# Rebalancing the attention loop between ScalarE and VectorE: attention-output evacuation, the second half of the query stack, and the waits that follow them

A Trainium2 kernel in raw Bass, reviewed for correctness before it was run.

## The reference

~~~python
import numpy as np
import jax
import jax.numpy as jnp
def _softmax(x, axis=-1):
    return jax.nn.softmax(x, axis=axis)
def _gelu(x):
    return jax.nn.gelu(x, approximate=True)
def _silu(x):
    return jax.nn.silu(x)
def _sigmoid(x):
    return jax.nn.sigmoid(x)
def _layernorm(x, axis=-1, eps=1e-05):
    m = jnp.mean(x, axis=axis, keepdims=True)
    v = jnp.var(x, axis=axis, keepdims=True)
    return (x - m) / jnp.sqrt(v + eps)
def _scatter_add(tgt, idx, src, axis=0):
    return tgt.at[idx].add(src)
def _segment_sum(src, seg, n):
    return jax.ops.segment_sum(src, seg, n)
kernel_name = 'mk_prb_d1_jaxref_r8_b8db9f'
def setup_inputs(seed: int=0):
    np.random.seed(seed)
    _w = jnp.asarray
    def _L0_attn_setup():
        import jax, jax.numpy as jnp
        import numpy as np
        WIDTH = 256
        NUM_HEADS = 16
        HEAD_DIM = WIDTH // NUM_HEADS
        ROPE_DIMS = HEAD_DIM // 2
        WINDOW = 64
        ROPE_BASE = 10000.0
        NEG_INF = -1000000000.0
        def apply_rope(x, dims, offset=0, base=ROPE_BASE):
            L = x.shape[2]
            half = dims // 2
            pos = (offset + jnp.arange(L)).astype(x.dtype)
            inv_freq = jnp.exp(-jnp.log(jnp.asarray(base, x.dtype)) * (jnp.arange(0, dims, 2).astype(x.dtype) / dims))
            theta = pos[:, None] * inv_freq[None, :]
            cos = jnp.cos(theta)[None, None]
            sin = jnp.sin(theta)[None, None]
            x1 = x[..., :half]
            x2 = x[..., half:dims]
            rest = x[..., dims:]
            rx1 = x1 * cos - x2 * sin
            rx2 = x1 * sin + x2 * cos
            return jnp.concatenate([rx1, rx2, rest], axis=-1)
        key = jax.random.key(seed)
        ks = jax.random.split(key, 6)
        B, L, D, hd = (2, 256, WIDTH, HEAD_DIM)
        x = jax.random.normal(ks[0], (B, L, D), dtype=jnp.float32)
        Wq = jax.random.normal(ks[1], (D, D), dtype=jnp.float32) * 0.02
        Wk = jax.random.normal(ks[2], (D, hd), dtype=jnp.float32) * 0.02
        Wv = jax.random.normal(ks[3], (D, hd), dtype=jnp.float32) * 0.02
        Wo = jax.random.normal(ks[4], (D, D), dtype=jnp.float32) * 0.02
        bo = jax.random.normal(ks[5], (D,), dtype=jnp.float32) * 0.02
        return {'x': x, 'Wq': Wq, 'Wk': Wk, 'Wv': Wv, 'Wo': Wo, 'bo': bo}
    _L0_attn_in = _L0_attn_setup()
    def _L0_ffn_setup():
        import jax, jax.numpy as jnp
        import numpy as np
        B, T, D = (2, 128, 256)
        E, F, K = (64, 64, 4)
        S, HS = (2, 64 * 4)
        key = jax.random.key(seed)
        ks = jax.random.split(key, 9)
        s = 0.02
        f32 = jnp.float32
        return {'x': jax.random.normal(ks[0], (B, T, D), f32), 'router_w': jax.random.normal(ks[1], (D, E), f32) * s, 'router_bias': jnp.zeros((E,), f32), 'wg': jax.random.normal(ks[2], (E, D, F), f32) * s, 'wu': jax.random.normal(ks[3], (E, D, F), f32) * s, 'wd': jax.random.normal(ks[4], (E, F, D), f32) * s, 'swg': jax.random.normal(ks[5], (S, D, HS), f32) * s, 'swu': jax.random.normal(ks[6], (S, D, HS), f32) * s, 'swd': jax.random.normal(ks[7], (S, HS, D), f32) * s}
    _L0_ffn_in = _L0_ffn_setup()
    _d = {'L0_attn_x': _L0_attn_in['x'], 'L0_attn_Wq': _L0_attn_in['Wq'], 'L0_attn_Wk': _L0_attn_in['Wk'], 'L0_attn_Wv': _L0_attn_in['Wv'], 'L0_attn_Wo': _L0_attn_in['Wo'], 'L0_attn_bo': _L0_attn_in['bo'], 'L0_ffn_router_w': _L0_ffn_in['router_w'], 'L0_ffn_router_bias': _L0_ffn_in['router_bias'], 'L0_ffn_wg': _L0_ffn_in['wg'], 'L0_ffn_wu': _L0_ffn_in['wu'], 'L0_ffn_wd': _L0_ffn_in['wd'], 'L0_ffn_swg': _L0_ffn_in['swg'], 'L0_ffn_swu': _L0_ffn_in['swu'], 'L0_ffn_swd': _L0_ffn_in['swd']}
    _x0 = _d['L0_attn_x']
    _d['L0_attn_x'] = jax.random.normal(jax.random.fold_in(jax.random.key(seed), 1), (4, 512, 256), dtype=_x0.dtype)
    del _x0
    return _d
def reference(L0_attn_x, L0_attn_Wq, L0_attn_Wk, L0_attn_Wv, L0_attn_Wo, L0_attn_bo, L0_ffn_router_w, L0_ffn_router_bias, L0_ffn_wg, L0_ffn_wu, L0_ffn_wd, L0_ffn_swg, L0_ffn_swu, L0_ffn_swd):
    def _L0_attn_ref(x, Wq, Wk, Wv, Wo, bo):
        import jax, jax.numpy as jnp
        import numpy as np
        WIDTH = 256
        NUM_HEADS = 16
        HEAD_DIM = WIDTH // NUM_HEADS
        ROPE_DIMS = HEAD_DIM // 2
        WINDOW = 64
        ROPE_BASE = 10000.0
        NEG_INF = -1000000000.0
        def apply_rope(x, dims, offset=0, base=ROPE_BASE):
            L = x.shape[2]
            half = dims // 2
            pos = (offset + jnp.arange(L)).astype(x.dtype)
            inv_freq = jnp.exp(-jnp.log(jnp.asarray(base, x.dtype)) * (jnp.arange(0, dims, 2).astype(x.dtype) / dims))
            theta = pos[:, None] * inv_freq[None, :]
            cos = jnp.cos(theta)[None, None]
            sin = jnp.sin(theta)[None, None]
            x1 = x[..., :half]
            x2 = x[..., half:dims]
            rest = x[..., dims:]
            rx1 = x1 * cos - x2 * sin
            rx2 = x1 * sin + x2 * cos
            return jnp.concatenate([rx1, rx2, rest], axis=-1)
        B, L, D = x.shape
        H, hd = (NUM_HEADS, HEAD_DIM)
        scale = hd ** (-0.5)
        q = (x @ Wq).reshape(B, L, H, hd).transpose(0, 2, 1, 3)
        k = (x @ Wk).reshape(B, L, 1, hd).transpose(0, 2, 1, 3)
        v = (x @ Wv).reshape(B, L, 1, hd).transpose(0, 2, 1, 3)
        q = apply_rope(q, ROPE_DIMS)
        k = apply_rope(k, ROPE_DIMS)
        i = jnp.arange(L)[:, None]
        j = jnp.arange(L)[None, :]
        allowed = (i - j >= 0) & (i - j < WINDOW)
        mask = jnp.where(allowed, 0.0, NEG_INF).astype(x.dtype)
        scores = jnp.einsum('bhqd,bkd->bhqk', q, k[:, 0]) * scale
        scores = scores + mask[None, None]
        attn = jax.nn.softmax(scores, axis=-1)
        out = jnp.einsum('bhqk,bkd->bhqd', attn, v[:, 0])
        out = out.transpose(0, 2, 1, 3).reshape(B, L, D)
        return out @ Wo + bo
    def _L0_ffn_ref(x, router_w, router_bias, wg, wu, wd, swg, swu, swd):
        import jax, jax.numpy as jnp
        import numpy as np
        B, T, D = (2, 128, 256)
        E, F, K = (64, 64, 4)
        S, HS = (2, 64 * 4)
        b, t, d = x.shape
        flat = x.reshape(b * t, d)
        n = flat.shape[0]
        logits = flat @ router_w
        scores = jax.nn.softmax(logits, axis=-1)
        _, topk_idx = jax.lax.top_k(logits + router_bias, K)
        topk_scores = jnp.take_along_axis(scores, topk_idx, axis=-1)
        topk_scores = topk_scores / topk_scores.sum(axis=-1, keepdims=True)
        comb = jnp.zeros((n, E), dtype=flat.dtype).at[jnp.arange(n)[:, None], topk_idx].set(topk_scores)
        g = jax.nn.silu(jnp.einsum('nd,edf->nef', flat, wg))
        u = jnp.einsum('nd,edf->nef', flat, wu)
        routed = jnp.einsum('ne,nef,efd->nd', comb, g * u, wd)
        sg = jax.nn.silu(jnp.einsum('nd,sdh->nsh', flat, swg))
        su = jnp.einsum('nd,sdh->nsh', flat, swu)
        shared = jnp.einsum('nsh,shd->nd', sg * su, swd)
        return (routed + shared).reshape(b, t, d)
    x = L0_attn_x
    xn = _layernorm(x, axis=-1)
    x = x + _L0_attn_ref(xn, L0_attn_Wq, L0_attn_Wk, L0_attn_Wv, L0_attn_Wo, L0_attn_bo) + _L0_ffn_ref(xn, L0_ffn_router_w, L0_ffn_router_bias, L0_ffn_wg, L0_ffn_wu, L0_ffn_wd, L0_ffn_swg, L0_ffn_swu, L0_ffn_swd)
    return x
_drawn_inputs = setup_inputs
def setup_inputs(seed=0):
    import zlib
    import numpy as np
    out = dict(_drawn_inputs(seed))
    spreads = {'L0_ffn_router_bias': (0.0, 0.8)}
    factors = {'L0_attn_Wq': 8.0,
     'L0_attn_Wk': 8.0,
     'L0_attn_Wv': 3.671,
     'L0_attn_Wo': 3.648,
     'L0_attn_bo': 45.002,
     'L0_ffn_router_w': 8.0,
     'L0_ffn_wg': 8.0,
     'L0_ffn_wu': 8.0,
     'L0_ffn_wd': 8.0,
     'L0_ffn_swg': 8.0,
     'L0_ffn_swu': 8.0,
     'L0_ffn_swd': 8.0}
    for name, (base, spread) in spreads.items():
        noise = np.random.default_rng([zlib.crc32(name.encode()), seed]).standard_normal(out[name].shape)
        drawn = base * np.exp(spread * noise) if base else spread * noise
        out[name] = jnp.asarray(drawn.astype(out[name].dtype))
    for name, factor in factors.items():
        out[name] = (out[name] * factor).astype(out[name].dtype)
    return out
~~~

## The kernel before

This version passed the check below.

Parts that the change does not touch are left out, as marked.

~~~python
import itertools
from contextlib import ExitStack
import numpy as np
import concourse.bass as bass
from concourse import mybir
B, L, D = 4, 512, 256
H, HD = 16, 16
ROT = HD // 4
WINDOW = 64
ROPE_BASE = 10000.0
MASKED = -1.0e9
E, F, TOPK = 64, 64, 4
S, HS = 2, 256
P = 128
NT = B * L // P
TPB = L // P
NC = D // P
QB = P // WINDOW
NBLK = NT * TOPK + E - 1
GS = 4
NGRP = -(-NBLK // GS)
NQK = (H + 1) * HD
NPROJ = NQK + HD + E
FC = S * HS // P
QPARTS = (0, 0, 0, 1, 1, 2)
KPARTS = (0, 1, 2, 0, 1, 0)
SROWS = len(QPARTS) * HD
MROWS = 2
QROWS = 16
EDGE = QROWS - 1
NQG = P // QROWS
NEAR = WINDOW + EDGE
KROWS = SROWS + MROWS + 2 * EDGE
GT = 4
WE = 2 * NC * F
EPS = 1e-5
LIFT = 2.0 ** 14
BEYOND, TAKEN = 3.0e38, -3.0e38
def layout_constants():
# ... lines 40 to 44 left out
    f32 = {
# ... lines 46 to 48 left out
        "ends": np.tile(P * np.arange(E), (P, 1)),
        "row": P * part[:, None],
    }
    b16 = {
# ... lines 53 to 55 left out
        "ramp": np.tile(np.arange(P), (P, 1)),
# ... lines 57 to 62 left out
    sees = np.tile(sees.reshape(2 * EDGE, 1, QROWS), (1, NQG * H, 1)).reshape(2 * EDGE, NQG * H * QROWS)
# ... lines 64 to 76 left out
        picks[m * NQG + np.arange(NQG), np.arange(NQG)] = 1.0
    edge_rows = np.ascontiguousarray(np.concatenate([sees] + edges + [picks.reshape(2 * EDGE, NQG * P)], 1))
    pack = lambda d: ({n: a.shape[1] for n, a in d.items()}, np.concatenate([np.asarray(a, np.float32) for a in d.values()], 1))
    w32, a32 = pack(f32)
    w16, a16 = pack(b16)
    to_b16 = lambda a: ((a.view(np.uint32) + 0x8000) >> 16).astype(np.uint16)
    return (w32, a32), (w16, to_b16(a16)), to_b16(edge_rows)
SEMAPHORES = (
    "x0 x1 x2 x3 edges picks c32 router wproj c16 bias scattered wsh wshd wo v1_0 v1_1 v1_2 v1_3 placed0 placed1 bo base_stored0 base_stored1 "
    "w0 w1 w2 w3 w4 w5 w6 w7 wdn0 wdn1 wdn2 wdn3 wdn4 wdn5 wdn6 wdn7 acc0 acc1 acc2 acc3 xrow0 xrow1 xrow2 xrow3 xrow4 xrow5 xrow6 xrow7 y0 y1 out "
    "x_T kvr proj q_T k_T by_query max_T by_key weighted o_T a_T shared projected g_T up down "
    "totals ranked expert_row attended "
    "root normed_act xT_out logit proj_q kv_out expo q_part q_out exp aT th gT_out silu y_out "
    "stats moments var scaled rs normed biased route member totals_read rank_read slots rows "
    "q_left diag wslice shifted gate k_out k_near o_out max mpart max_out rden a_tok ah hs h y_out_dve gT_dve expert_read with_x with_bo based sum "
    "v_fill fill prep roped k_split weights down_weights "
).split() + [f"fetched{T}" for T in range(NT - 1)] + [f"last_fetched{k}" for k in range(TOPK)]
def columns(t, widths):
    r, o = {}, 0
    for n, w in widths.items():
        r[n] = t[:, o:o + w]
        o += w
    return r
class Region:
    def __init__(self, t):
        self.t, self.o = t, 0
    def take(self, n, dt=mybir.dt.float32):
# ... lines 104 to 109 left out
def build(nc, x, Wq, Wk, Wv, Wo, bo, router_w, router_bias, wg, wu, wd, swg, swu, swd, c32, c16, edges, w32, w16, out):
    f32, bf16, f16 = mybir.dt.float32, mybir.dt.bfloat16, mybir.dt.float16
    i32, u32 = mybir.dt.int32, mybir.dt.uint32
    ALU, ACT, AX = mybir.AluOpType, mybir.ActivationFunctionType, mybir.AxisListType
    ctx = ExitStack()
    s = {n: ctx.enter_context(nc.semaphore("s_" + n)) for n in SEMAPHORES}
    def sb(name, shape, dt=f32):
        return ctx.enter_context(nc.sbuf_tensor(name, shape, dt))
    def in_steps(v, *dims):
        return bass.AP(v.tensor, v.offset, [list(v.ap[0])] + [list(d) for d in dims])
    psum = ctx.enter_context(nc.psum_tensor("bank", [P, 8 * 512], f32))
# ... lines 121 to 133 left out
    base_d = nc.dram_tensor("base_d", (NT, P, D), f32, kind="Internal").ap()
    xs_d = nc.dram_tensor("xs_d", (NT * P * TOPK, D), f32, kind="Internal").ap()
    y_d = nc.dram_tensor("y_d", (NBLK * P, D), f32, kind="Internal").ap()
# ... lines 137 to 151 left out
    EG = 8
    GW = EG * WE
# ... lines 154 to 159 left out
    VW = 2 * HD
# ... lines 161 to 171 left out
    SCORES_AT = ar.o // D
    NQ = 3
# ... lines 174 to 199 left out
    NX, NW = 8, 4
# ... lines 201 to 205 left out
    OTHER_DOWN = NT * TOPK // GS + 1
# ... lines 207 to 213 left out
    PICKS_AT = NT - 2
    aTb = yb[1][:, 0, :].rearrange("p (c n) -> p c n", c=NC)
    ob = [yb[1][:, 1 + i, :] for i in range(2)]
    XB = NT * TOPK
# ... lines 218 to 220 left out
    GN = GT * P
# ... lines 222 to 224 left out
    LATE_AT = af.o // D + E - 1
    acc = af.take(NT * D).rearrange("p (t d) -> p t d", t=NT)
    ACC_AT = af.o // D + E - 1
# ... lines 228 to 234 left out
    PER_T = QB * 2
    LOADS = {"wproj": 3 * 16, "wsh": 2 * S * 16, "wo": 4 * 16, "w": 2 * NC * 16, "wdn": 2 * 16}
    XT = lambda T: (T + 1) * PER_T
    last_fill = 1 + 2 + 2
    NHID = NT // GT * FC
# ... lines 240 to 249 left out
    FETCH_FIRST = 4
    SUM_FIRST = (10, 11, 12)
    FIRST = 10
    ROUTE = ((1, 1, 1), (1, 0, 1))
    route_at = lambda T: ROUTE[T] if T < len(ROUTE) else (0, 0, 2 - T % 2 if T < 12 else 1)
    EXPERT_ROW, EXPONENTS, BIAS_AT = 13, 4, 18
    SCATTERED_AT = lambda T: 6 if T in (NT - 4, NT - 3) else 4
    NORM = ((0,), (1,), (2, 3))
    on_act = lambda T: T % TPB >= TPB // 2
    ready = lambda T: (s["normed_act" if on_act(T) else "normed"], T // TPB * (TPB // 2) + T % (TPB // 2) + 1)
    AHEAD = (2,)
    LATE_TILES = (((3,), (), (4, 5), (6,)), ((7,), (), (), (8,))) + tuple(((), (), (t,), ()) for t in range(9, NT))
    late_tile = lambda T, i: LATE_TILES[T][i] if T < len(LATE_TILES) else ()
    proj_bank = lambda T: bank[5 if T in (4, 6) else 7]
    KVR = P
    KV_AT = 2
    kvr_of = lambda T: psum[:, KV_AT * 512 + T * KVR:KV_AT * 512 + (T + 1) * KVR]
    kvr_of_tiles = lambda lo, hi: psum[:, KV_AT * 512 + lo * KVR:KV_AT * 512 + hi * KVR].rearrange("p (t n) -> p t n", n=KVR)
    BUSY = 18
    in_group = lambda G: range(G * GS, min((G + 1) * GS, NBLK))
    up_bank_of = lambda G: bank[1 + G % 2]
    y_banks = lambda G: ((bank[3], bank[5]), (bank[6], bank[7]))[G % 2]
    turn_bank = lambda b: bank[4 * (b % 2)]
    turned = lambda b: (s["gT_dve"] if b % 2 == 0 else s["gT_out"], b // 2 + 1)
    turns_of = lambda G: [[b for b in range(4 * G + 6 + 2 * k, 4 * G + 8 + 2 * k) if b < XB] for k in range(2)]
    stack_bank = lambda T: bank[4 if T else 7]
    def tensor(pe):
        small_reader = []
        wide_reader = []
        def wide_free():
            if wide_reader:
                sem, n = wide_reader[-1]
                pe.wait_ge(sem, n)
        def small_free():
            if small_reader:
                sem, n = small_reader[-1]
                pe.wait_ge(sem, n)
        def transpose_x(T):
            b, t = divmod(T, TPB)
            if T == 0:
                pe.wait_ge(s["c32"], 16)
            sem, n = ready(T)
            pe.wait_ge(sem, n)
            if T >= 2:
                pe.wait_ge(s["xT_out"], T - 1)
            pe.transpose(bank[T % 2][:, 0:P], x_n[b][:, t, 0::NC], ident)
            pe.transpose(bank[T % 2][:, P:2 * P], x_n[b][:, t, 1::NC], ident).then_inc(s["x_T"], 1)
        def keys_and_logits(T):
            if T == 0:
                pe.wait_ge(s["router"], 16)
                pe.wait_ge(s["wproj"], LOADS["wproj"])
            pe.wait_ge(s["xT_out"], T + 1)
            for c in range(NC):
                ins = pe.matmul(kvr_of(T)[:, 0:2 * HD + E], xnT[:, c, T * P:(T + 1) * P], wproj[:, c, H * HD:],
                                start=c == 0, stop=c == NC - 1)
            ins.then_inc(s["kvr"], 1)
        def kvr_read():
            pe.wait_ge(s["biased"], 2)
            pe.wait_ge(s["logit"], 2)
            pe.wait_ge(s["kv_out"], B)
        def busy():
            pe.wait_ge(s["fill"], 1)
# ... lines 312 to 314 left out
        def project(T):
# ... lines 316 to 320 left out
            elif T == 6:
                pe.wait_ge(s["proj_q"], 5)
            for c in range(NC):
                ins = pe.matmul(proj_bank(T)[:, 0:H * HD], xnT[:, c, T * P:(T + 1) * P], wproj[:, c, 0:H * HD],
                                start=c == 0, stop=c == NC - 1)
            ins.then_inc(s["proj"], 1)
        def stack(T, i):
            if T == 0 and i == 0:
                pe.wait_ge(s["c16"], 16)
                pe.wait_ge(s["fill"], 1 + 2)
            if i == 0:
                pe.wait_ge(s["q_left"], 2 * T + 2)
            if T == 0 and i == 0:
                wide_free()
                wide_reader.append((s["q_out"], 2))
            if T == 1 and i == 0:
                kvr_read()
            if T or i:
                pe.wait_ge(s["q_out"], 2 * T + i)
            o = stack_bank(T)[:, :].bitcast(bf16).rearrange("p (h n) -> p h n", n=P)
            for h in range(8):
                ins = pe.transpose(o[0:SROWS + MROWS, h, :], qrow[T % 2][:, 8 * i + h, :], identb)
            ins.then_inc(s["q_T"], 1)
        def stack_k(T):
            pe.wait_ge(s["k_split"], T // TPB + 1)
            small_free()
            pe.transpose(small16[0:SROWS + MROWS, 0:P], ktok[:, T, :], identb).then_inc(s["k_T"], 1)
            small_reader.append((s["k_out"], T + 1))
        def maxima(T, w):
            if w == 0:
                pe.wait_ge(s["k_near"], T + 1)
                pe.wait_ge(s["q_out"], 2 * T + 2)
            if T == 0 and w == 0:
                pe.wait_ge(s["edges"], 3 * 16)
            for e in range(2):
                n = PER_T * T + 2 * w + e
                if n >= 2:
                    pe.wait_ge(s["max"], n - 1)
                for i in range(4):
                    u, g = 4 * w + 2 * e + i // 2, i % 2
                    at = u % 4 * QROWS + 1
                    ins = pe.matmul(bank[e][:, i * NEAR:(i + 1) * NEAR],
                                    qS[0:KROWS, T % NQ, u, 8 * g:8 * g + 8, :].rearrange("p h q -> p (h q)"),
                                    kN[0:KROWS, near_of(T), u, at:at + NEAR], start=True, stop=True)
                ins.then_inc(s["by_query"], 1)
        def place(T):
            pe.wait_ge(s["mpart"], 2 * T + 2)
            small_free()
            maxima_of = negmax[T % 2].rearrange("p m n -> p (m n)")
            if T < NT - 1:
                pe.transpose(small16[0:MROWS * H, 0:P], maxima_of, identb).then_inc(s["max_T"], 1)
            else:
                for g in range(2):
# ... lines 374 to 376 left out
        def scores(T, w, e):
            n = PER_T * T + 2 * w + e
            if w == 0 and e == 0:
                pe.wait_ge(s[f"placed{T % 2}"], (T // 2 + 1) * MROWS * 16)
            if n == 0:
                pe.wait_ge(s["rank_read"], 2)
            if n >= 2:
                pe.wait_ge(s["exp"], n - 1)
            for i in range(2):
                u = 4 * w + 2 * e + i
                ins = pe.matmul(bank[2 + e][:, i * 256:(i + 1) * 256], kN[0:KROWS, near_of(T), u, :],
                                qS[0:KROWS, T % NQ, u, :, :].rearrange("p h q -> p (h q)"), start=True, stop=True)
            ins.then_inc(s["by_key"], 1)
        def last_scores(w):
            T = NT - 1
            for e in range(2):
                pe.wait_ge(s["exp"], PER_T * T + 2 * w + e - 1)
                for i in range(2):
                    u = 4 * w + 2 * e + i
# ... lines 396 to 398 left out
        def last_maxima(w):
            if w == 0:
                pe.wait_ge(s["max_out"], NT)
                pe.wait_ge(s["picks"], 16)
            for e in range(2):
                for i in range(2):
                    u = 4 * w + 2 * e + i
                    ins = pe.matmul(bank[2 + e][:, i * 256:(i + 1) * 256], picks[:, u, :], last_negmaxT[0:MROWS * NQG, :],
                                    start=False, stop=i == 1, skip_group_check=True)
                ins.then_inc(s["by_key"], 1)
        def weigh(T, w):
            n = QB * T + w
            pe.wait_ge(s["exp"], 2 * n + 2)
            if w == 1:
                v = v0[:, T, :]
            else:
                v = v1[:, T, :]
                if T % TPB == 0:
                    pe.wait_ge(s[f"v1_{T // TPB}"], 32)
                if T:
                    pe.wait_ge(s["o_out"], T)
                else:
                    pe.wait_ge(s["proj_q"], 2 * TPB - 1)
                    pe.wait_ge(s["kv_out"], B)
            by_head = probs[n % 2].rearrange("p (u h q) -> p u h q", u=4, h=H)
            for j in range(4):
                ins = pe.matmul(bank[5][32 * j:32 * j + 32, w * 256:(w + 1) * 256], v,
                                by_head[:, :, 4 * j:4 * j + 4, :].rearrange("p u h q -> p u (h q)"), start=True, stop=True)
            ins.then_inc(s["weighted"], 1)
        def tokens(T):
            pe.wait_ge(s["o_out"], T + 1)
            small_free()
            for g in range(4):
                ins = pe.transpose(small_bank[:, g * P:(g + 1) * P], oT[:, g, :], ident)
            ins.then_inc(s["o_T"], 1)
            small_reader.append((s["a_tok"], T + 1))
        def attention(T):
            pe.wait_ge(s["a_tok"], T + 1)
            for c in range(NC):
                ins = pe.transpose(small_bank[:, c * P:(c + 1) * P], a_tok[:, c * P:(c + 1) * P], ident)
            ins.then_inc(s["a_T"], 1)
            small_reader.append((s["aT"], T + 1))
        def project_out(T):
            if T == 0:
                pe.wait_ge(s["wo"], LOADS["wo"])
            pe.wait_ge(s["aT"], T + 1)
            wide_free()
            for c in range(NC):
# ... lines 447 to 458 left out
        def rank(i):
            pe.wait_ge(s["biased"], 1)
            pe.wait_ge(s["logit"], 1)
            pe.wait_ge(s["kv_out"], 2)
            pe.wait_ge(s["member"], i + 1)
            here = member[:, 8 * i:8 * i + 8, :]
# ... lines 465 to 470 left out
        def expert_row():
            pe.wait_ge(s["diag"], 1)
            wide_free()
            pe.matmul(bank[7][:, 0:P], onesf, diag, start=True, stop=True).then_inc(s["expert_row"], 1)
            wide_reader.append((s["expert_read"], 1))
        def hidden(i, half):
            g, k = divmod(i, FC)
            ex, f0 = divmod(k * P, HS)
            if half == 0:
                if i == 0:
                    pe.wait_ge(s["wsh"], LOADS["wsh"])
                if i == 2:
                    pe.wait_ge(s["y_out"], 2 * NGRP - 2)
                    pe.wait_ge(s["y_out_dve"], 2)
                if i >= 3:
                    pe.wait_ge(s["hs"], i - 2)
            for c in range(NC):
                ins = pe.matmul((gate_bank(i), up_bank(i))[half], wsh[:, c, half, ex, f0:f0 + P],
# ... lines 489 to 491 left out
        def shared():
            for kind, i in shared_units():
# ... lines 494 to 497 left out
                else:
# ... lines 499 to 501 left out
                    if T >= 2:
                        pe.wait_ge(s["based"], T - 1)
                    pe.wait_ge(s["hs"], (T // GT + 1) * FC)
                    for k in range(FC):
                        ins = pe.matmul(shared_bank(T), hs[T // GT % 2][:, k, t * P:(t + 1) * P], wshd[:, k, :], start=k == 0,
                                        stop=k == FC - 1)
                    ins.then_inc(s["projected"], 1)
        def turn(b):
            pe.wait_ge(s[f"xrow{b % NX}"], (b // NX + 1) * 16)
            if b >= 2:
                sem, n = turned(b - 2)
                pe.wait_ge(sem, n)
            elif b == 0:
                pe.wait_ge(s["max"], XT(NT - 1))
            else:
                pe.wait_ge(s["q_out"], 2 * NT)
            o = turn_bank(b)
            for c in range(NC):
                ins = pe.transpose(o[:, c * P:(c + 1) * P], xrow[b % NX][:, c::NC], ident)
            ins.then_inc(s["g_T"], 1)
        def turns(lo, hi):
            for b in range(lo, hi):
                turn(b)
        block_reg = [[ctx.enter_context(pe.register(f"block{n}_{i}")) for i in range(GS)] for n in range(2)]
        def find(G):
            if G == 0:
                pe.wait_ge(s["wslice"], 1)
            pe.load(block_reg[G % 2], wslice[0:1, 2, G * GS:(G + 1) * GS])
        def up(i):
            G, j = divmod(i, GS)
            if i == GS:
                pe.wait_ge(s["exp"], XT(NT - 1))
            if i < XB:
                sem, n = turned(i)
                pe.wait_ge(sem, n)
            pe.wait_ge(s["weights"], i + 1)
            o = pe.snap(block_reg[G % 2][j], min_val=0, max_val=(XB - 1) * D)
            for c in range(NC):
                ins = pe.matmul(up_bank_of(G)[:, j * P:(j + 1) * P], wcur[i % NW][:, c * 2 * F:(c + 1) * 2 * F],
                                x_half[c][:, bass.ds(o, P)], start=c == 0, stop=c == NC - 1)
            ins.then_inc(s["up"], 1)
        def ups(G):
            for i in in_group(G):
                up(i)
        def down(G):
            if G == 0:
                pe.wait_ge(s["o_out"], NT)
                pe.wait_ge(s["exp"], XT(NT - 1))
            if G == 1:
                pe.wait_ge(s["aT"], NT)
                pe.wait_ge(s["with_x"], NT)
            pe.wait_ge(s["h"], G + 1)
            pe.wait_ge(s["down_weights"], in_group(G).stop)
            if G >= 2:
                pe.wait_ge(s["y_out"], 2 * (G - 1))
            for i in in_group(G):
                j = i % GS
                for half, o in enumerate(y_banks(G)):
                    rows64 = slice(half * F, (half + 1) * F)
# ... lines 561 to 646 left out
        for G in range(1, NGRP + 1):
# ... lines 648 to 662 left out
            for b in turns_of(G)[1]:
                turn(b)
        pe.wait_ge(s["with_x"], NT)
        shared()
    def scalar(act):
        act.dma_start(cf[:, :], c32).then_inc(s["c32"], 16)
        act.dma_start(wproj[:, :, NQK + HD:], rows(router_w)).then_inc(s["router"], 16)
        def root(n):
            ts = slice(NORM[n][0] * TPB, (NORM[n][-1] + 1) * TPB)
            act.wait_ge(s["var"], n + 1)
            act.activation(newt[:, ts], var[:, ts], ACT.Sqrt).then_inc(s["root"], 1)
        def normalize(T):
            b, t = divmod(T, TPB)
            n = min(b, 2)
            act.wait_ge(s["scaled"], 2 * n + 2)
            act.activation(x_n[b][:, t, :], x_in[b][:, t, :], ACT.Identity, bias=newt[:, T:T + 1],
                           scale=rstd[:, T:T + 1]).then_inc(s["normed_act"], 1)
        def copy_xT(T):
            act.wait_ge(s["x_T"], T + 1)
            act.activation(xnT[:, :, T * P:(T + 1) * P], bank[T % 2][:, 0:D].rearrange("p (c n) -> p c n", c=NC),
                           ACT.Copy).then_inc(s["xT_out"], 1)
        def copy_q(T):
            act.wait_ge(s["proj"], T + 1)
            act.activation(qkv[:, T, 0:H * HD], proj_bank(T)[:, 0:H * HD], ACT.Copy, scale=0.5).then_inc(s["proj_q"], 1)
        def copy_kv(b):
            ts = slice(b * TPB, (b + 1) * TPB)
            act.wait_ge(s["kvr"], ts.stop)
            act.activation(qkv[:, ts, H * HD:NQK + HD], kvr_of_tiles(ts.start, ts.stop)[:, :, 0:2 * HD], ACT.Copy,
                           scale=0.5).then_inc(s["kv_out"], 1)
        def copy_logits(i):
            act.wait_ge(s["biased"], i + 1)
            act.activation(logit[:, 8 * i:8 * i + 8, :], kvr_of_tiles(8 * i, 8 * i + 8)[:, :, 2 * HD:2 * HD + E],
                           ACT.Copy).then_inc(s["logit"], 1)
        def cast(T, part):
            q, qt = qk[:, T, 0:H, :], qtok[T % 2]
            n, first = QPARTS.count(part), QPARTS.index(part)
            if part == 0:
                if T >= 2:
                    act.wait_ge(s["q_T"], 2 * (T - 2) + 2)
                act.wait_ge(s["roped"], T + 1)
            else:
                act.wait_ge(s["q_left"], 2 * T + 1)
            source = q if part == 0 else rest
            act.activation(qt[:, :, first:first + n, :], source.unsqueeze(2).to_broadcast([P, H, n, HD]),
                           ACT.Copy).then_inc(s["q_part"], 1)
        def stack(T, i):
            act.wait_ge(s["q_T"], 2 * T + i + 1)
            if T >= NQ and i == 0:
                act.wait_ge(s["by_key"], XT(T - NQ))
            o = stack_bank(T)[:, :].bitcast(bf16).rearrange("p (h n) -> p h n", n=P)
            act.activation(qS[0:SROWS + MROWS, T % NQ, :, 8 * i:8 * i + 8, :].rearrange("p u h q -> p h u q"),
                           o[0:SROWS + MROWS].rearrange("p h (u q) -> p h u q", u=NQG), ACT.Copy).then_inc(s["q_out"], 1)
        def scores(T, w, e):
            n = QB * T + w
            if n >= 2 and e == 0:
                act.wait_ge(s["weighted"], n - 1)
            act.wait_ge(s["by_key"], 2 * n + e + 1)
            act.activation(probs[n % 2][:, e * 512:(e + 1) * 512], bank[2 + e][:, :], ACT.Exp).then_inc(s["exp"], 1)
        def attention(T):
            act.wait_ge(s["a_T"], T + 1)
            if T:
                act.wait_ge(s["attended"], T)
            act.activation(aTb, small_bank[:, 0:D].rearrange("p (c n) -> p c n", c=NC), ACT.Copy).then_inc(s["aT"], 1)
        def exponents():
            act.wait_ge(s["shifted"], 1)
            act.activation(expo, expo, ACT.Exp).then_inc(s["expo"], 1)
        def shared():
            for i in range(NHID):
                act.wait_ge(s["shared"], i + 1)
                if i >= 2:
                    act.wait_ge(s["ah"], i - 1)
                act.activation(th[i % 2], gate_bank(i), ACT.Tanh, scale=0.5).then_inc(s["th"], 1)
        def turn(b):
            if b == 1:
                act.wait_ge(s["q_left"], 2 * NT)
                act.wait_ge(s["weighted"], QB * (NT - 2))
            elif b == FIRST + 1:
                act.wait_ge(s["k_T"], NT)
                act.wait_ge(s["q_T"], 2 * NT)
                act.wait_ge(s["proj"], NT)
                act.wait_ge(s["weighted"], QB * NT)
            elif b in (SCORES_AT, SCORES_AT + 1):
                act.wait_ge(s["by_key"], XT(NT - 1))
                act.wait_ge(s["a_T"], NT)
                act.wait_ge(s["attended"], NT)
            act.wait_ge(s["g_T"], b + 1)
            act.activation(xall[:, b * D:(b + 1) * D], turn_bank(b)[:, 0:D], ACT.Copy).then_inc(s["gT_out"], 1)
        def silu(G):
            n = len(in_group(G)) * P
            act.wait_ge(s["up"], in_group(G).stop)
            if G:
                act.wait_ge(s["h"], G)
            act.activation(sg[0:F, 0:n], up_bank_of(G)[0:F, 0:n], ACT.Silu).then_inc(s["silu"], 1)
        def copy_y(G):
            n = len(in_group(G))
# ... lines 758 to 763 left out
            for half, o in enumerate(y_banks(G)[0:2 if G < NGRP - 2 else 1]):
                act.activation(yb[G % 2][:, 0:n, half * P:(half + 1) * P], o[:, 0:n * P].rearrange("p (j d) -> p j d", d=P),
                               ACT.Copy).then_inc(s["y_out"], 1)
        act.wait_ge(s["v_fill"], 3)
        act.activation(unread[:, :], v1[:, 0, 0:1], ACT.Sqrt)
# ... lines 769 to 795 left out
                stack(0, 0)
            if T == 14:
                cast(1, 1)
            if T == 15:
                stack(0, 1)
        copy_kv(B - 1)
        copy_logits(0)
        copy_q(AHEAD[0])
        copy_logits(1)
        for T in range(NT):
            for t in late_tile(T, 0):
                copy_q(t)
            if T + 2 < NT:
                cast(T + 2, 0)
            if T + 1 < NT:
                stack(T + 1, 0)
            for t in late_tile(T, 1):
                copy_q(t)
            if T + 2 < NT:
                cast(T + 2, 1)
            for t in late_tile(T, 2):
                copy_q(t)
            if T:
                scores(T - 1, 0, 0)
            if T > 1:
                attention(T - 2)
            if T:
                scores(T - 1, 0, 1)
                scores(T - 1, 1, 0)
                scores(T - 1, 1, 1)
            for t in late_tile(T, 3):
                copy_q(t)
            if T + 1 < NT:
                stack(T + 1, 1)
            if T == 0:
                act.wait_ge(s["c32"], 16)
                act.activation(unread[:, :], ident[:, 0:1], ACT.Exp)
            if T == EXPONENTS:
                exponents()
        scores(NT - 1, 0, 0)
        scores(NT - 1, 0, 1)
        turn(1)
        scores(NT - 1, 1, 0)
        scores(NT - 1, 1, 1)
        turn(3)
        attention(NT - 2)
        turn(5)
# ... lines 843 to 861 left out
    def vector(dve):
# ... lines 863 to 879 left out
        def scale(n):
            ts = slice(NORM[n][0] * TPB, (NORM[n][-1] + 1) * TPB)
            dve.wait_ge(s["root"], n + 1)
            rs(dve.reciprocal(rstd[:, ts], newt[:, ts]))
            rs(dve.tensor_tensor(newt[:, ts], rstd[:, ts], rstd[:, ts], ALU.mult))
# ... lines 885 to 889 left out
        def normalize(b, n):
            dve.wait_ge(s["scaled"], 2 * n + 1)
            for t in range(TPB // 2):
                T = b * TPB + t
                dve.tensor_scalar(x_n[b][:, t, :], x_in[b][:, t, :], mv[:, T, 0:1], rstd[:, T:T + 1],
                                  ALU.subtract, ALU.mult).then_inc(s["normed"], 1)
        def stack(T):
            dve.wait_ge(s["k_T"], T + 1)
            if T == 0:
                dve.wait_ge(s["fill"], last_fill)
            else:
                dve.wait_ge(s["k_near"], T)
            dve.tensor_copy(kS[0:SROWS + MROWS, T % 2, WINDOW:], small16[0:SROWS + MROWS, 0:P])
            dve.tensor_copy(kS[0:SROWS + MROWS, (T + 1) % 2, 0:WINDOW],
                            small16[0:SROWS + MROWS, P - WINDOW:P]).then_inc(s["k_out"], 1)
        def near(T):
            there = [t for t in range(T) if near_of(t) == near_of(T)]
            if there:
                dve.wait_ge(s["by_key"], XT(there[-1]))
            dve.wait_ge(s["k_out"], T + 1)
            to, of = kN[0:SROWS + MROWS, near_of(T)], kS[0:SROWS + MROWS, T % 2, :]
            n = WINDOW // QROWS
            dve.tensor_copy(in_steps(to, (n * P, QB), (P + QROWS, n), (1, NEAR + 1)),
                            in_steps(of, (WINDOW, QB), (QROWS, n), (1, NEAR + 1))).then_inc(s["k_near"], 1)
        def leave(T, part):
            q, qt = qk[:, T, 0:H, :], qtok[T % 2]
            dve.wait_ge(s["q_part"], 2 * T + part + 1)
            if part:
                dve.wait_ge(s["q_left"], 2 * T + 1)
            dve.tensor_tensor(qt[:, :, QPARTS.index(2), :] if part else rest, rest if part else q,
                              qt[:, :, QPARTS.index(part), :], ALU.subtract).then_inc(s["q_left"], 1)
        def maxima(T, w):
            for e in range(2):
                dve.wait_ge(s["by_query"], PER_T * T + 2 * w + e + 1)
                dve.tensor_reduce(maxf[T % 2][:, w * 8 + 4 * e:w * 8 + 4 * e + 4],
                                  bank[e][:, 0:4 * NEAR].rearrange("p (g n) -> p g n", g=4), AX.X, ALU.max,
                                  negate=True).then_inc(s["max"], 1)
        def split(T):
            m, f = negmax[T % 2], maxf[T % 2]
            dve.wait_ge(s["max"], XT(T))
            if T >= 2:
                dve.wait_ge(s["max_T"], T - 1)
            dve.tensor_copy(m[:, 0, :], f).then_inc(s["mpart"], 1)
            dve.wait_ge(s["mpart"], 2 * T + 1)
            dve.tensor_tensor(m[:, 1, :], f, m[:, 0, :], ALU.subtract).then_inc(s["mpart"], 1)
        def place(T):
            dve.wait_ge(s["max_T"], T + 1)
            if T >= 2:
                dve.wait_ge(s[f"placed{T % 2}"], T // 2 * MROWS * 16)
            if T < NT - 1:
                dve.tensor_copy(negmaxT[T % 2][0:MROWS * H, :], small16[0:MROWS * H, 0:P]).then_inc(s["max_out"], 1)
            else:
                dve.tensor_copy(last_negmaxT[0:MROWS * NQG, :], small16[0:MROWS * NQG, 0:2 * P]).then_inc(s["max_out"], 1)
        def output(T):
            dve.wait_ge(s["weighted"], QB * T + 2)
            if T:
                dve.wait_ge(s["o_T"], T)
            dve.tensor_copy(oT.rearrange("p g (a q) -> p a g q", q=QROWS),
                            bank[5][:, :].rearrange("p (a g q) -> p a g q", g=4, q=QROWS)).then_inc(s["o_out"], 1)
        def tokens(T):
            o = small_bank[:, :].rearrange("p (j c) -> p j c", c=2 * HD)
            dve.wait_ge(s["o_T"], T + 1)
            if T:
                dve.wait_ge(s["a_T"], T)
            dve.reciprocal(rden.unsqueeze(2), o[:, :, HD:HD + 1]).then_inc(s["rden"], 1)
            dve.wait_ge(s["rden"], T + 1)
            dve.tensor_tensor(a_tok.rearrange("p (j c) -> p j c", c=HD), o[:, :, 0:HD],
                              rden.unsqueeze(2).to_broadcast([P, H, HD]), ALU.mult).then_inc(s["a_tok"], 1)
        def add_x(T):
            b, t = divmod(T, TPB)
            dve.wait_ge(s["attended"], T + 1)
            if T >= 2:
                dve.wait_ge(s[f"base_stored{T % 2}"], T // 2 * 16)
            dve.tensor_tensor(ob[T % 2], bank[7][:, 0:D], x_in[b][:, t, :], ALU.add).then_inc(s["with_x"], 1)
        def turn(b):
            if b == 0:
                dve.wait_ge(s["q_part"], 2 * NT)
                dve.wait_ge(s["k_T"], NT)
                dve.wait_ge(s["weighted"], QB * (NT - 2))
            elif b == FIRST:
                dve.wait_ge(s["q_T"], 2 * NT)
                dve.wait_ge(s["proj"], NT)
                dve.wait_ge(s["weighted"], QB * NT)
            elif b in (SCORES_AT, SCORES_AT + 1):
                dve.wait_ge(s["by_key"], XT(NT - 1))
                dve.wait_ge(s["a_T"], NT)
                dve.wait_ge(s["attended"], NT)
            dve.wait_ge(s["g_T"], b + 1)
            dve.tensor_copy(xall[:, b * D:(b + 1) * D], turn_bank(b)[:, 0:D]).then_inc(s["gT_dve"], 1)
        route_n = [0]
        def chain(ins):
# ... lines 981 to 984 left out
        def routing():
# ... lines 986 to 989 left out
            for i in range(2):
                ts = slice(8 * i, 8 * i + 8)
                dve.wait_ge(s["kvr"], ts.stop)
                dve.wait_ge(s["kv_out"], 2 * (i + 1))
                dve.tensor_tensor(biased[:, ts, 0:E], kvr_of_tiles(ts.start, ts.stop)[:, :, 2 * HD:2 * HD + E],
                                  bias_sb[:, :].unsqueeze(1).to_broadcast([P, 8, E]), ALU.add).then_inc(s["biased"], 1)
# ... lines 996 to 1117 left out
        def add_shared(T):
# ... lines 1119 to 1121 left out
            dve.wait_ge(s["projected"], T + 1)
            dve.tensor_tensor(acc[:, T, :], acc[:, T, :], shared_bank(T), ALU.add).then_inc(s["based"], 1)
        def sum_up(T):
            a = acc[:, T, :]
            if T in SUM_FIRST:
                dve.wait_ge(s["with_bo"], T // TPB + 1)
            else:
                dve.wait_ge(s["based"], T + 1)
            if T < NT - 1:
                dve.wait_ge(s[f"fetched{T}"], TOPK * 16)
            for k in range(TOPK):
                if T == NT - 1:
                    dve.wait_ge(s[f"last_fetched{k}"], 16)
                if k:
                    dve.wait_ge(s["sum"], TOPK * T + k)
                dve.scalar_tensor_tensor(a, yk[:, T, k, :], gate[:, T, k:k + 1], a, ALU.mult,
                                         ALU.add).then_inc(s["sum"], 1)
        every = range(TPB)
        statistics(0, every)
# ... lines 1141 to 1169 left out
        for T in range(NT):
# ... lines 1171 to 1174 left out
            if T + 2 < NT:
                leave(T + 2, 0)
            if T > 2:
                add_x(T - 3)
            if T > 1:
                tokens(T - 2)
            for _ in range(steps[0]):
                next(route, None)
            maxima(T, 1)
            split(T)
            for _ in range(steps[1]):
                next(route, None)
            if T + 2 < NT:
                leave(T + 2, 1)
            place(T)
            for _ in range(steps[2]):
                next(route, None)
            if T + 1 < NT:
                near(T + 1)
            if T:
                output(T - 1)
        turn(0)
        add_x(NT - 3)
        tokens(NT - 2)
        turn(2)
        output(NT - 1)
        turn(4)
        add_x(NT - 2)
        tokens(NT - 1)
        turn(6)
        hidden(0)
        turn(8)
# ... lines 1207 to 1239 left out
    def gpsimd(pool):
# ... lines 1241 to 1245 left out
        for r in qrow:
            pool.memset(r[:, :, SROWS:], 0.0).then_inc(s["fill"], 1)
        pool.memset(kS[:, :, :], 0.0).then_inc(s["fill"], 1)
        pool.memset(kN[0:SROWS + MROWS], 0.0).then_inc(s["fill"], 1)
        pool.wait_ge(s["fill"], last_fill)
        prep_n = [0]
# ... lines 1252 to 1390 left out
    def sync(sp):
# ... lines 1392 to 1468 left out
        DOWN_AT, NEXT_DOWN_AT = 7, 12
# ... lines 1470 to 1564 left out
_INS = ["x", "Wq", "Wk", "Wv", "Wo", "bo", "router_w", "router_bias", "wg", "wu", "wd", "swg", "swu", "swd"]
def kernel(**inputs):
# ... lines 1567 to 1573 left out
    args = [nc.dram_tensor(n, a.shape, mybir.dt.from_np(a.dtype), kind="ExternalInput").ap() for n, a in arrays.items()]
    out = nc.dram_tensor("out_0", (B, L, D), mybir.dt.float32, kind="ExternalOutput").ap()
# ... lines 1576 to 1579 left out
~~~

## The change

The change evens out the load of the two PSUM-evacuating engines in the attention loop. ScalarE takes over copying the weighted values out of bank 5 into `oT` for the first `OUT_ACT` tiles. VectorE takes over the second half of each query stack from tile 2 on, and ScalarE issues the next first-part cast one step earlier. Two new semaphores, `o_act` and `q_half`, carry the moved completions, and the helpers `half_done` and `out_done` give TensorE the right semaphore and count per tile.

~~~diff
--- before.py
+++ after.py
@@ -85,11 +85,11 @@
     "x0 x1 x2 x3 edges picks c32 router wproj c16 bias scattered wsh wshd wo v1_0 v1_1 v1_2 v1_3 placed0 placed1 bo base_stored0 base_stored1 "
     "w0 w1 w2 w3 w4 w5 w6 w7 wdn0 wdn1 wdn2 wdn3 wdn4 wdn5 wdn6 wdn7 acc0 acc1 acc2 acc3 xrow0 xrow1 xrow2 xrow3 xrow4 xrow5 xrow6 xrow7 y0 y1 out "
     "x_T kvr proj q_T k_T by_query max_T by_key weighted o_T a_T shared projected g_T up down "
     "totals ranked expert_row attended "
-    "root normed_act xT_out logit proj_q kv_out expo q_part q_out exp aT th gT_out silu y_out "
+    "root normed_act xT_out logit proj_q kv_out expo q_part q_out exp aT o_act th gT_out silu y_out "
     "stats moments var scaled rs normed biased route member totals_read rank_read slots rows "
-    "q_left diag wslice shifted gate k_out k_near o_out max mpart max_out rden a_tok ah hs h y_out_dve gT_dve expert_read with_x with_bo based sum "
+    "q_left q_half diag wslice shifted gate k_out k_near o_out max mpart max_out rden a_tok ah hs h y_out_dve gT_dve expert_read with_x with_bo based sum "
     "v_fill fill prep roped k_split weights down_weights "
 ).split() + [f"fetched{T}" for T in range(NT - 1)] + [f"last_fetched{k}" for k in range(TOPK)]
 def columns(t, widths):
     r, o = {}, 0
@@ -265,8 +265,11 @@
     KV_AT = 2
     kvr_of = lambda T: psum[:, KV_AT * 512 + T * KVR:KV_AT * 512 + (T + 1) * KVR]
     kvr_of_tiles = lambda lo, hi: psum[:, KV_AT * 512 + lo * KVR:KV_AT * 512 + hi * KVR].rearrange("p (t n) -> p t n", n=KVR)
     BUSY = 18
+    OUT_ACT = NT - 2
+    half_done = lambda T, i: (s["q_out"], 2 * T + i + 1 if T < 2 else T + 3) if T < 2 or i == 0 else (s["q_half"], T - 1)
+    out_done = lambda T: (s["o_act"], T + 1) if T < OUT_ACT else (s["o_out"], T - OUT_ACT + 1)
     in_group = lambda G: range(G * GS, min((G + 1) * GS, NBLK))
     up_bank_of = lambda G: bank[1 + G % 2]
     y_banks = lambda G: ((bank[3], bank[5]), (bank[6], bank[7]))[G % 2]
     turn_bank = lambda b: bank[4 * (b % 2)]
@@ -335,9 +338,10 @@
                 wide_reader.append((s["q_out"], 2))
             if T == 1 and i == 0:
                 kvr_read()
             if T or i:
-                pe.wait_ge(s["q_out"], 2 * T + i)
+                sem, n = half_done(T, 0) if i else half_done(T - 1, 1)
+                pe.wait_ge(sem, n)
             o = stack_bank(T)[:, :].bitcast(bf16).rearrange("p (h n) -> p h n", n=P)
             for h in range(8):
                 ins = pe.transpose(o[0:SROWS + MROWS, h, :], qrow[T % 2][:, 8 * i + h, :], identb)
             ins.then_inc(s["q_T"], 1)
@@ -348,9 +352,10 @@
             small_reader.append((s["k_out"], T + 1))
         def maxima(T, w):
             if w == 0:
                 pe.wait_ge(s["k_near"], T + 1)
-                pe.wait_ge(s["q_out"], 2 * T + 2)
+                sem, n = half_done(T, 1)
+                pe.wait_ge(sem, n)
             if T == 0 and w == 0:
                 pe.wait_ge(s["edges"], 3 * 16)
             for e in range(2):
                 n = PER_T * T + 2 * w + e
@@ -415,9 +420,10 @@
                 v = v1[:, T, :]
                 if T % TPB == 0:
                     pe.wait_ge(s[f"v1_{T // TPB}"], 32)
                 if T:
-                    pe.wait_ge(s["o_out"], T)
+                    sem, n = out_done(T - 1)
+                    pe.wait_ge(sem, n)
                 else:
                     pe.wait_ge(s["proj_q"], 2 * TPB - 1)
                     pe.wait_ge(s["kv_out"], B)
             by_head = probs[n % 2].rearrange("p (u h q) -> p u h q", u=4, h=H)
@@ -425,9 +431,10 @@
                 ins = pe.matmul(bank[5][32 * j:32 * j + 32, w * 256:(w + 1) * 256], v,
                                 by_head[:, :, 4 * j:4 * j + 4, :].rearrange("p u h q -> p u (h q)"), start=True, stop=True)
             ins.then_inc(s["weighted"], 1)
         def tokens(T):
-            pe.wait_ge(s["o_out"], T + 1)
+            sem, n = out_done(T)
+            pe.wait_ge(sem, n)
             small_free()
             for g in range(4):
                 ins = pe.transpose(small_bank[:, g * P:(g + 1) * P], oT[:, g, :], ident)
             ins.then_inc(s["o_T"], 1)
@@ -513,9 +520,10 @@
                 pe.wait_ge(sem, n)
             elif b == 0:
                 pe.wait_ge(s["max"], XT(NT - 1))
             else:
-                pe.wait_ge(s["q_out"], 2 * NT)
+                sem, n = half_done(NT - 1, 1)
+                pe.wait_ge(sem, n)
             o = turn_bank(b)
             for c in range(NC):
                 ins = pe.transpose(o[:, c * P:(c + 1) * P], xrow[b % NX][:, c::NC], ident)
             ins.then_inc(s["g_T"], 1)
@@ -544,9 +552,10 @@
             for i in in_group(G):
                 up(i)
         def down(G):
             if G == 0:
-                pe.wait_ge(s["o_out"], NT)
+                sem, n = out_done(NT - 1)
+                pe.wait_ge(sem, n)
                 pe.wait_ge(s["exp"], XT(NT - 1))
             if G == 1:
                 pe.wait_ge(s["aT"], NT)
                 pe.wait_ge(s["with_x"], NT)
@@ -722,8 +731,14 @@
             act.wait_ge(s["a_T"], T + 1)
             if T:
                 act.wait_ge(s["attended"], T)
             act.activation(aTb, small_bank[:, 0:D].rearrange("p (c n) -> p c n", c=NC), ACT.Copy).then_inc(s["aT"], 1)
+        def output(T):
+            act.wait_ge(s["weighted"], QB * T + 2)
+            if T:
+                act.wait_ge(s["o_T"], T)
+            act.activation(oT.rearrange("p g (a q) -> p a g q", q=QROWS),
+                           bank[5][:, :].rearrange("p (a g q) -> p a g q", g=4, q=QROWS), ACT.Copy).then_inc(s["o_act"], 1)
         def exponents():
             act.wait_ge(s["shifted"], 1)
             act.activation(expo, expo, ACT.Exp).then_inc(s["expo"], 1)
         def shared():
@@ -804,9 +819,9 @@
         copy_logits(1)
         for T in range(NT):
             for t in late_tile(T, 0):
                 copy_q(t)
-            if T + 2 < NT:
+            if T < 2:
                 cast(T + 2, 0)
             if T + 1 < NT:
                 stack(T + 1, 0)
             for t in late_tile(T, 1):
@@ -824,10 +839,14 @@
                 scores(T - 1, 1, 0)
                 scores(T - 1, 1, 1)
             for t in late_tile(T, 3):
                 copy_q(t)
-            if T + 1 < NT:
+            if T == 0:
                 stack(T + 1, 1)
+            if 0 < T and T + 3 < NT:
+                cast(T + 3, 0)
+            if 0 < T <= OUT_ACT:
+                output(T - 1)
             if T == 0:
                 act.wait_ge(s["c32"], 16)
                 act.activation(unread[:, :], ident[:, 0:1], ACT.Exp)
             if T == EXPONENTS:
@@ -901,8 +920,15 @@
                 dve.wait_ge(s["k_near"], T)
             dve.tensor_copy(kS[0:SROWS + MROWS, T % 2, WINDOW:], small16[0:SROWS + MROWS, 0:P])
             dve.tensor_copy(kS[0:SROWS + MROWS, (T + 1) % 2, 0:WINDOW],
                             small16[0:SROWS + MROWS, P - WINDOW:P]).then_inc(s["k_out"], 1)
+        def stack_half(T):
+            dve.wait_ge(s["q_T"], 2 * T + 2)
+            if T >= NQ:
+                dve.wait_ge(s["by_key"], XT(T - NQ))
+            o = stack_bank(T)[:, :].bitcast(bf16).rearrange("p (h n) -> p h n", n=P)
+            dve.tensor_copy(qS[0:SROWS + MROWS, T % NQ, :, 8:16, :].rearrange("p u h q -> p h u q"),
+                            o[0:SROWS + MROWS].rearrange("p h (u q) -> p h u q", u=NQG)).then_inc(s["q_half"], 1)
         def near(T):
             there = [t for t in range(T) if near_of(t) == near_of(T)]
             if there:
                 dve.wait_ge(s["by_key"], XT(there[-1]))
@@ -941,10 +967,9 @@
             else:
                 dve.tensor_copy(last_negmaxT[0:MROWS * NQG, :], small16[0:MROWS * NQG, 0:2 * P]).then_inc(s["max_out"], 1)
         def output(T):
             dve.wait_ge(s["weighted"], QB * T + 2)
-            if T:
-                dve.wait_ge(s["o_T"], T)
+            dve.wait_ge(s["o_T"], T)
             dve.tensor_copy(oT.rearrange("p g (a q) -> p a g q", q=QROWS),
                             bank[5][:, :].rearrange("p (a g q) -> p a g q", g=4, q=QROWS)).then_inc(s["o_out"], 1)
         def tokens(T):
             o = small_bank[:, :].rearrange("p (j c) -> p j c", c=2 * HD)
@@ -1183,16 +1208,18 @@
             maxima(T, 1)
             split(T)
             for _ in range(steps[1]):
                 next(route, None)
+            if 0 < T < NT - 1:
+                stack_half(T + 1)
             if T + 2 < NT:
                 leave(T + 2, 1)
             place(T)
             for _ in range(steps[2]):
                 next(route, None)
             if T + 1 < NT:
                 near(T + 1)
-            if T:
+            if T > OUT_ACT:
                 output(T - 1)
         turn(0)
         add_x(NT - 3)
         tokens(NT - 2)
~~~

## The check

The check is the build for the chip, then a run in the instruction-level simulator with its race detector on. The run must end, and the outputs must be finite and agree with the reference within bounds. The ways it can end:

A. it passes
B. a data race: two accesses to the same memory (SBUF, PSUM or DRAM) that nothing orders, a PSUM bank conflict among them
C. a semaphore race: a wait that different increments can meet, or an increment or clear that is not ordered with a wait and can change what the wait sees
D. deadlock or hang: instructions wait on each other for ever, whether the build finds the cycle, the simulator stops, or the run times out
E. NaN or inf turns up in an output or on the way
F. wrong values: finite, but they differ from the reference by more than the check allows
G. a read of memory that was never written or still holds another tile's data, or an access out of bounds
H. the build refuses the kernel: no space, an operand or instruction that the hardware rules do not allow, or a check of the builder such as low-precision accumulation
I. the chip stops the program with an error

## The review, before the run

**Semaphore counts.**
- `q_out`: ScalarE issues stack(0,0), (0,1), (1,0), (1,1), then only (T,0). The values are 1 to 4, then T+3, which is what `half_done` returns.
- `q_half`: `stack_half(T + 1)` runs for tiles 2 to 15, so tile T gives T-1, as `half_done` says.
- `o_act`: `0 < T <= OUT_ACT` gives outputs 0 to 13, values 1 to 14. `o_out`: tiles 14 and 15, values 1 and 2. `out_done` matches both.
- `q_part`: the cast order stays (2,0), (2,1), (3,0), (3,1), (4,0), and so on. `leave` therefore still waits on the right counts.
- Each new semaphore has one incrementing engine. The total is about 154, under the 256 on the core, of which some are reserved.

**Bank 4 (query stack).** PE writes half 1 after `half_done(T, 0)`, VectorE reads it after `q_T`, and PE writes the next tile after `half_done(T - 1, 1)`. `turn(1)` waits for the last VectorE read. Safe.

**`qS`.** `stack_half` waits `by_key` at `XT(T - NQ)`, as ScalarE did. `q_half` also implies ScalarE's half 0, because PE's half 1 waited for it. Safe.

**`oT` and bank 5.** The ScalarE copy waits `weighted` and `o_T`. The handover to VectorE at tile 14 is ordered through `o_T >= 14`. Safe.

**`qtok` and `rest`.** The earlier `cast(T + 3, 0)` still waits for `q_T` of tile T+1. Safe.

**Shapes.** Both moved copies keep three free dimensions. PSUM is only read, and both engines may do that.

**Deadlock.** ScalarE now waits for `weighted` at the end of a trip, and VectorE waits for `q_T` before `place`. With a natural PE order neither closes a cycle, though the PE main loop is not shown.

**Least trusted place: `weigh` on TensorE.** It sets `n = QB * T + w`, and after the branch it picks its operand with `probs[n % 2]`. The new lines inside the w = 0 branch are `sem, n = out_done(T - 1)` and `pe.wait_ge(sem, n)`. They overwrite `n` before it is used. The old line, `pe.wait_ge(s["o_out"], T)`, did not touch it.

For w = 0 the buffer should be `probs[2T % 2]`, always `probs[0]`.
- T = 1 to 14: `n` becomes T, so every odd tile reads `probs[1]`.
- T = 15: `out_done(14)` is (`o_out`, 1), so `probs[1]` again.
- Even T, and all w = 1 calls, still pick correctly.

At T = 1, `weigh(1, 0)` waits `exp >= 6` and then reads `probs[1]`. That buffer holds tile 0's second half (index 1), and ScalarE is about to refill it with index 3. The refill in `scores(1, 1, 0)` waits only `weighted >= n - 1 = 2` and `by_key >= 7`. `weigh(1, 0)` produces `weighted = 3`, so that guard does not cover it. It was written for a reader of index 1, which is `weigh(0, 1)`.

The remaining possible order is through `by_key`. It would help only if PE issued `weigh(T, 0)` before `scores(T, 1, 0)`. Those scores need only `exp >= 4T + 1`, while `weigh(T, 0)` needs `4T + 2` and the previous output copy. A pipelined loop issues the scores first. ScalarE's Exp write and PE's read of `probs[1]` then have no order between them.

If the hidden loop does place `weigh` first, the accesses are ordered. Odd tiles would then multiply their `v` by the previous tile's probabilities, giving finite wrong values. The buffer was written earlier, so NaN from unwritten memory is not expected.

The other new unpackings are harmless. `maxima` reassigns `n` in its loop, and `stack`, `tokens` and `turn` do not use it afterwards.

Chances: A 2%, B 77%, C 1%, D 4%, E 1%, F 13%, G 1%, H 1%, I 0%.

Forecast: B

## The result

The version failed with a data race.

~~~text
RaceCondition: Single-core race (core 0)
READ(xall) without proper synchronization with prior op WRITE(xall) which is Activation instruction #72, but this READ is only synchronized with Activation instructions through #71.
Prior Instruction I-5001 : ACT Activation wait:S[s_by_key]>=7 out=[dt.float32@xall_set+13424:[[16384, 128], [1, 512]]] in=[dt.float32@bank_set+1024:[[4096, 128], [1, 512]], 0, 1, 0] func=ActivationFunctionType.Exp  update:S[s_exp]++1
Current Instruction I-899 :  PE Matmult wait:S[s_o_act]>=1 out=[dt.float32@bank_set+2560:[[4096, 32], [1, 256]]] in=[dt.float32@xall_set+13424:[[16384, 128], [256, 4], [1, 64]], dt.float32@xall_set+11920:[[16384, 128], [1, 32]]] start_tensor_calc=True stop_tensor_calc=True tile_size=(128, 32) tile_position=(0, 0) 
~~~

## The repair

A later version passed the same check. Against the failing version:

~~~diff
--- before.py
+++ after.py
@@ -415,20 +415,20 @@
             n = QB * T + w
             pe.wait_ge(s["exp"], 2 * n + 2)
             if w == 1:
                 v = v0[:, T, :]
             else:
                 v = v1[:, T, :]
                 if T % TPB == 0:
                     pe.wait_ge(s[f"v1_{T // TPB}"], 32)
                 if T:
-                    sem, n = out_done(T - 1)
-                    pe.wait_ge(sem, n)
+                    sem, before = out_done(T - 1)
+                    pe.wait_ge(sem, before)
                 else:
                     pe.wait_ge(s["proj_q"], 2 * TPB - 1)
                     pe.wait_ge(s["kv_out"], B)
             by_head = probs[n % 2].rearrange("p (u h q) -> p u h q", u=4, h=H)
             for j in range(4):
                 ins = pe.matmul(bank[5][32 * j:32 * j + 32, w * 256:(w + 1) * 256], v,
                                 by_head[:, :, 4 * j:4 * j + 4, :].rearrange("p u h q -> p u (h q)"), start=True, stop=True)
             ins.then_inc(s["weighted"], 1)
         def tokens(T):
~~~

## Why

**The fault.** In `weigh`, TensorE sets `n = QB * T + w`. That is the index of the half-tile of probabilities to consume. The change puts these lines in the w = 0 branch:

`sem, n = out_done(T - 1)`
`pe.wait_ge(sem, n)`

The wait itself is right, but the unpacking rebinds `n`. The line further down, `by_head = probs[n % 2]`, then uses a semaphore threshold as a buffer index. The old `pe.wait_ge(s["o_out"], T)` left `n` alone.

**The arithmetic.** For w = 0, `n` should be 2T, so the buffer should always be `probs[0]`. `out_done(T - 1)` gives (`o_act`, T) for T = 1 to 14 and (`o_out`, 1) for T = 15. Tiles 1, 3, 5, 7, 9, 11, 13 and 15 therefore read `probs[1]`. Even tiles come out right by parity, tile 0 takes the other branch, and w = 1 never rebinds.

**Matching the message.**
- The matmul waits `S[s_o_act]>=1`, which is `out_done(0)`, so T = 1 and w = 0. Its output at +2560 is bank 5, column 0 (5 × 512).
- The Exp waits `S[s_by_key]>=7`. With `2 * n + e + 1`, that is n = 3, e = 0, so `scores(1, 1, 0)`. Its input at +1024 is bank 2. It writes 512 columns of `probs[1]` at +13424, the address the matmul reads.

**What orders them.** `weigh(1, 0)` had already waited `exp` >= 2 × 2 + 2 = 6, computed before the rebinding. The sixth Exp that raises `exp` is `scores(1, 0, 1)`, directly ahead of `scores(1, 1, 0)` on ScalarE. That fits "only synchronized with Activation instructions through #71", with #72 as the seventh of them.

In the other direction, `scores(1, 1, 0)` waits `weighted` >= 2, which is `weigh(0, 1)`. `weigh(1, 0)` raises it only to 3, so it does not hold the write back. An order through `by_key` would need TensorE to issue `weigh(1, 0)` before those scores. The report of an unordered earlier write points to the scores being issued first.

**The repair.** It renames the threshold: `sem, before = out_done(T - 1)` and `pe.wait_ge(sem, before)`. The semaphore and value waited for are unchanged, and `n` stays 2T. The matmul reads `probs[0]`, which `exp` >= 2n + 2 covers. The next write to that buffer is index 2T + 2, which waits `weighted` >= 2T + 1, the value `weigh(T, 0)` itself produces. Both directions are ordered on the intended buffer, so this is a cure and does not merely silence the detector. The diff has no other changed line. The moved evacuations, `half_done`, `stack_half` and `out_done` itself are in the version that passed.

**Not settled.** The run stopped at this pair, so wrong values and the later odd tiles were not run. Code order alone shows that no interleaving makes `probs[1]` the right buffer. It holds either the previous tile's second half, the same tile's second half, or a mixture.

## On a chip

Yes, it would do harm: the odd tiles would weight the values of their first half (w = 0) by another half's probabilities and give wrong attention rows, with nothing in the code to report it, whichever way the timing fell (not run). The wrong index rests on the code. That nothing else would order the Exp write and the matmul read rests on the Trainium skill's "Trainium Architecture — The Big Picture", which says the engines run in parallel and synchronise only through semaphores.

## The review in hindsight

The review forecast B and named the cause. The deciding step was to follow `n` past the new wait to its later use: "They overwrite `n` before it is used." It then put numbers on T = 1 and predicted the very pair reported: `weigh(1, 0)` against `scores(1, 1, 0)`, with `by_key >= 7` and a `weighted` guard of 2 that the reader would raise only to 3.

It also separated a race from wrong values by asking whether TensorE issues the scores before `weigh`. It chose the race from the thresholds: the scores need `exp >= 4T + 1`, `weigh` needs `4T + 2`. The TensorE loop that would settle this is left out above, so the remaining 13% on F was fair. Its checks of the other moved work fit the passing version, which keeps all of it. No real flaw stands out.

## What to carry to other kernels

When a wait is rewritten to unpack a (semaphore, count) pair, check every name it binds against all later uses in the same function, above all short names such as `n` that also index a double buffer. Work out the buffer index for at least one odd and one even trip, because a wrong index can agree with the right one by parity on half of them. A reader on the wrong slot of a double buffer can escape the guards written for that slot, so the failure can show as a race although the edited wait is correct.
